# A change to a kernel

A Trainium2 kernel in raw Bass. Each change is traced through the code before it is run; then its result is given, and at the end why.

## The inputs

From the reference program:

~~~python
kernel_name = 'mk_gps_d1_gnn_r32_2ffeb4'
~~~

The reference program's inputs, by name, type and shape:

~~~text
x: float32 [512, 1024]
src: int32 [8192]
dst: int32 [8192]
L0_gnn_W_hh: float32 [2048, 1024]
L0_gnn_b_hh: float32 [1024]
L0_gnn_W_oo: float32 [2048, 1024]
L0_gnn_b_oo: float32 [1024]
L0_gnn_W_ho: float32 [2048, 1024]
L0_gnn_b_ho: float32 [1024]
L0_gnn_W_a: float32 [1024, 1]
L0_gnn_b_a: float32 [1]
L0_gnn_W_hn: float32 [2048, 1024]
L0_gnn_b_hn: float32 [1024]
L0_gnn_W_on: float32 [2048, 1024]
L0_gnn_b_on: float32 [1024]
L0_mix_w_qkv: float32 [1024, 3072]
L0_mix_b_qkv: float32 [3072]
L0_mix_w_proj: float32 [1024, 1024]
L0_mix_b_proj: float32 [1024]
L0_ffn_ln1_g: float32 [1024]
L0_ffn_ln1_b: float32 [1024]
L0_ffn_w1: float32 [128, 1024]
L0_ffn_b1: float32 [128]
L0_ffn_ln2_g: float32 [128]
L0_ffn_ln2_b: float32 [128]
L0_ffn_w2: float32 [1024, 128]
L0_ffn_b2: float32 [1024]
~~~

## The kernel

This version passes the check below. Parts that the changes do not touch are left out, as marked.

~~~python
import numpy as np
import concourse.bass as bass
from concourse import mybir
F32 = mybir.dt.float32
F32R = mybir.dt.float32r
BF16 = mybir.dt.bfloat16
FP16 = mybir.dt.float16
I32 = mybir.dt.int32
U32 = mybir.dt.uint32
ALU = mybir.AluOpType
ACT = mybir.ActivationFunctionType
AX = mybir.AxisListType
RMAX = bass.bass_isa.ReduceOp.max
RADD = bass.bass_isa.ReduceOp.add
P = 128
N = 512
D = 1024
# ... lines 18 to 20 left out
MT = N // P
KT = D // P
CW = 512
# ... lines 24 to 26 left out
E_HH, E_OO = 256, 1280
T_HO = (E - E_HH - E_OO) // P
T_OO = E_OO // P
T_RAW = T_HO + T_OO
NB = N // P
S_HO = T_HO + NB - 1
S_OO = T_OO + NB - 1
T_GATHERED = S_HO + S_OO
UT = T_GATHERED + E_HH // P
PLACE = 13
LN_EPS = 1e-5
ROUND = 12582912.0
# ... lines 39 to 51 stand in the diff
ROWS.update({c: [1, 2, 3] for c in (ON0, ON1, BON0, BON1)})
ROWS.update({c: [0, 1] for c in HH})
FIRST = {}
_n = 0
for _c in range(CHUNKS):
    FIRST[_c] = _n
# ... lines 58 to 64 left out
SLOTS = 5
LAG = 2
SECOND = 5
PACKED = 12
WORDS = (T_GATHERED + PACKED - 1) // PACKED
ADDED_HERE = list(range(T_GATHERED))
HEAD = 4
# ... lines 72 to 75 left out
       [("z", a, j) for a in range(2) for j in range(4)]
# ... lines 77 to 88 stand in the diff
    table_d = nc.dram_tensor("edge_tables", (2 * 2 * N, D), F32, kind="Internal").ap()
# ... lines 90 to 95 left out
        at = place[0]
# ... lines 97 to 99 left out
    def sb(name, shape, dt, at=None):
        size = int(np.prod(shape[1:])) * mybir.dt.size(dt)
        return nc.alloc_sbuf_tensor_at(name, shape, dt, offset=region(size) if at is None else at)
    xT_hi = sb("xT_hi", [P, KT, N], F32R)
    at_xT_lo = region(KT * N * 4)
    xT_lo = sb("xT_lo", [P, KT, N], F32R, at_xT_lo)
    A_raw = sb("A_raw", [P, NB, N], F32, at_xT_lo)
    raw = sb("w_raw", [P, 2, HALF], F32)
    at_w_hi = region(RING * HALF * 4)
    w_hi = sb("w_hi", [P, RING, HALF], F32R, at_w_hi)
# ... lines 110 to 121 left out
    xn_raw = sb("xn_raw", [P, MT, D], F32, at_b)
    top = sb("top", [P, MT, D], F32, at_b)
    q8 = [sb(f"q8_{m}", [P, D], BF16, at_b + 4096 * m) for m in range(MT)]
    q8T = [sb(f"q8T_{m}", [P, KT, P], BF16, at_b + 4096 * m + 2048) for m in range(MT)]
# ... lines 126 to 134 stand in the diff
    y2 = [sb(f"y2_{m}", [P, H], F32, at_stage + 1024 * m + 512) for m in range(MT)]
    at_big = region(32768 + 16384)
# ... lines 137 to 144 stand in the diff
    ho_values = sb("ho_values", [P, T_HO, 2, S_HO], FP16, at_big + 16384)
    oo_values = sb("oo_values", [P, T_OO, 2, S_OO], FP16, at_big + 16384 + 11456)
    xn_hi = [sb(f"xn_hi{k}", [P, MT, P], F32R, at_big + 4096 * k) for k in range(KT)]
    xn_lo = [sb(f"xn_lo{k}", [P, MT, P], F32R, at_big + 4096 * k + 2048) for k in range(KT)]
    x2 = sb("x2", [P, MT, D], F32, at_big)
    hbuf = sb("hbuf", [P, MT, D], F32, at_big + 16384)
    at_q = region(8192)
# ... lines 152 to 168 left out
    dst_sorted = sb("dst_sorted", [P, T_GATHERED], F32, at_q + 6400)
# ... lines 170 to 175 stand in the diff
    oT_hi = [sb(f"oT_hi{k}", [P, N], F32R, (at_b + 8192, at_big + 40960)[k // 4] + 2048 * (k % 4))
             for k in range(KT)]
    oT_lo = [sb(f"oT_lo{k}", [P, N], F32R, (at_q, at_b)[k // 4] + 2048 * (k % 4)) for k in range(KT)]
    at_kv = region(8192)
    feat_src_lo = sb("feat_src_lo", [P, KT, E_HH], F32R, at_kv)
# ... lines 181 to 187 stand in the diff
    b1_bc = sb("b1_bc", [P, H], F32, at_kv + 4096)
# ... lines 189 to 194 left out
    at_bhl = region(4096)
# ... lines 196 to 203 stand in the diff
    z0 = sb("z0", [P, KT, P], F32, at_bhl)
# ... lines 205 to 207 left out
    zeros = sb("zeros", [P, P], FP16)
# ... lines 209 to 212 left out
    src_f = sb("src_f", [P, UT], F32)
    dst_f = sb("dst_f", [P, UT], F32)
# ... lines 215 to 217 left out
    place_of = sb("place_of", [P, 1 + NB], F32)
    far_dst = sb("far_dst", [P, T_GATHERED], F32)
    dst_t = sb("dst_t", [P, P], FP16)
# ... lines 221 to 226 stand in the diff
    rden = sb("rden", [P, NB], F32)
    logit_hh = sb("logit_hh", [P, 2, 2], F32)
    logit = sb("logit", [P, UT], F32)
    mx_e = sb("max_of_edge", [P, UT], F32)
    ex = sb("ex", [P, UT], F32)
    ex16 = sb("ex16", [P, UT], FP16)
    ex_hi = sb("ex_hi", [P, UT], F32)
    ex_lo = sb("ex_lo", [P, UT], F32)
# ... lines 235 to 249 left out
    bank = [t[:, i, :] for t in (bank_low, bank_high) for i in range(NB)]
    def sem(name):
        return nc.alloc_semaphore(name)
# ... lines 253 to 268 left out
    w_lo_done = sem("w_lo_done")
    seeded = sem("seeded")
    prod_ready = sem("prod_ready")
    evac_done = sem("evac_done")
    stage_stored = [sem(f"stage_stored{s}") for s in range(2)]
# ... lines 274 to 290 left out
    row_added_here = sem("row_added_here")
    first_halves = sem("first_halves")
    edge_dot = sem("edge_dot")
# ... lines 294 to 306 left out
    oT_lo_done = sem("oT_lo_done")
    places_ready = sem("places_ready")
# ... lines 309 to 313 left out
    parts_ready = sem("parts_ready")
# ... lines 315 to 323 stand in the diff
    hot_lo_done = sem("hot_lo_done")
# ... lines 325 to 330 stand in the diff
    z_psum = sem("z_psum")
# ... lines 332 to 334 left out
    bhn1_loaded = sem("bhn1_loaded")
# ... lines 336 to 343 stand in the diff
    bot_evac = sem("bot_evac")
# ... lines 345 to 377 left out
# ... lines 378 to 384 stand in the diff
        for i in range(len(ROWS[c])):
            if c in HH:
                bank_of[c, i] = (4 if c in (HHT0, HHB0) else 6) + i
            else:
                b = bank_of[c, i] = turn % 4
                turn += 1
# ... lines 391 to 398 stand in the diff
        for i in range(len(ROWS[c])):
            if c == HHT0:
                key = (T4, 2)
            elif c == HHT1 or bank_free[c, i][0] < c - 1:
# ... lines 403 to 409 stand in the diff
        return seed_order.index((c, i)) + 1
    def seeds_to(c):
        return sum(len(ROWS[b]) for b in BIASED if b < c)
    def stored_no(c):
        return sum(len(ROWS[b]) for b in STORED if b < c)
# ... lines 415 to 417 left out
    def _(sp):
        def load_x(m):
            sp.dma_start(x_in[:, m, :], x[m]).then_inc(x_loaded[m], 16)
        def load_half(c, h):
            sp.dma_start(raw[:, h, :], wt[WEIGHTS[c], :, h * HALF:(h + 1) * HALF]).then_inc(raw_loaded[h], 16)
# ... lines 423 to 436 stand in the diff
# ... lines 437 to 439 left out
        sp.dma_start(w1_raw[:, :], w1).then_inc(w12_loaded, 16)
# ... lines 441 to 444 left out
        for m in range(MT):
            sp.wait_ge(xn_ready, m + 1)
            sp.dma_start(xn_d[m], xn[:, m, :]).then_inc(xn_stored, 16)
        def load_next(c, h):
            sp.wait_ge(w_lo_done, 2 * (c - 1) + h + 1)
            load_half(c, h)
# ... lines 451 to 460 stand in the diff
                n = TABLES.index(c)
                for m in range(MT):
                    store(m % 2, table_tiles[2 * (n // 4) + 1 - n % 4 // 2, m, :, (n % 2) * CW:(n % 2 + 1) * CW], was_read(c, m))
            elif c in STORED:
                dram = mix_d if c in (PR0, PR1) else top_d
                col = 0 if c in (HN0, ON0, PR0) else CW
                for i, m in enumerate(ROWS[c]):
# ... lines 468 to 482 stand in the diff
        sp.dma_start(g1_bc[:, :], ln1_g.partition_broadcast(P)).then_inc(bc_loaded, 16)
        sp.dma_start(bb1_bc[:, :], ln1_b.partition_broadcast(P)).then_inc(bc_loaded, 16)
        sp.dma_start(b2_bc[:, :], b2.partition_broadcast(P)).then_inc(bc_loaded, 16)
# ... lines 486 to 491 stand in the diff
        for j, m in enumerate(ORDER):
            sp.wait_ge(o_done, 2 * (j + 1))
            sp.dma_start(out[m], hbuf[:, m, :]).then_inc(out_stored, 16)
        sp.wait_ge(out_stored, 16 * MT)
    @block.gpsimd
    def _(pool):
# ... lines 498 to 546 left out
        for t in range(T_GATHERED + LAG):
# ... lines 548 to 561 left out
            if u >= 0 and u not in ADDED_HERE:
                s = u % SLOTS
# ... lines 564 to 573 stand in the diff
            src_c, dst_c = {"r1": (0, 1), "r2": (2, 3), "r3": (8, 9)}[which]
            pool.tensor_tensor(sm[:, dst_c, m:m + 1], sm[:, src_c, m:m + 1], nhalf[:, 0:1], ALU.pow).then_inc(rstd_done, 1)
        for n, (m, which) in enumerate(POWERS):
# ... lines 577 to 582 left out
    def _(act):
# ... lines 584 to 593 left out
        def step(ins):
            steps[0] += 1
            ins.then_inc(act_step, 1)
            act.wait_ge(act_step, steps[0])
        def hi_half(c, h):
            if h == 0:
                act.wait_ge(prod_ready, FIRST[c - 1] + HEAD)
            elif c == BON1:
                act.wait_ge(prod_ready, FIRST[BON0] + HEAD)
            else:
                act.wait_ge(first_halves, c)
            act.wait_ge(raw_loaded[h], 16 * (c + 1))
            act.activation(w_half(c, h)[0], raw[:, h, :], ACT.Copy).then_inc(w_hi_done, 1)
# ... lines 607 to 617 left out
        def evac_stage(n, slot, free, b):
            act.wait_ge(prod_ready, n + 1 + HEAD)
            if not (isinstance(free, int) and free == 0):
                act.wait_ge(stage_stored[slot], free)
            act.activation(stage[:, slot, :], bank[b][:, :], ACT.Copy).then_inc(evac_done, 1)
        def seed(c, i):
            for nc_, ni in seeds.get((c, i), ()):
                act.wait_ge(bias_loaded, 16 * (BIASED.index(nc_) + 1))
                if nc_ in HH:
                    act.wait_ge(hh_open, 1)
                else:
                    act.wait_ge(*was_read(*bank_free[nc_, ni]))
                act.activation(bank[bank_of[nc_, ni]][:, :], bias_bc[:, :], ACT.Copy).then_inc(seeded, 1)
                if (nc_, ni) == seed_order[seeds_to(nc_ + 1) - 1] and nc_ != BIASED[-1]:
                    act.wait_ge(seeded, seeds_to(nc_ + 1))
                    load_bias(BIASED.index(nc_) + 1)
# ... lines 634 to 680 left out
        def exponents():
            act.wait_ge(ex_asked, 1)
            act.activation(ex[:, :], ex[:, :], ACT.Exp).then_inc(ex_done, 1)
        def hot_tiles(first, end):
# ... lines 685 to 698 stand in the diff
            if c == T4:
                split_feat(0)
# ... lines 701 to 707 stand in the diff
            if c == T4:
# ... lines 709 to 716 left out
            if c == K1:
# ... lines 718 to 732 stand in the diff
                    hot_tiles(*HOT_BEFORE[c, i])
# ... lines 734 to 738 left out
                elif c in (V0, V1):
                    act.wait_ge(prod_ready, n + 1 + HEAD)
                    act.activation(vbuf[:, m, :, 0:P], bank[bank_of[c, i]][:, :].rearrange("p (j e) -> p j e", j=4), ACT.Copy).then_inc(evac_done, 1)
                elif c in (Q0, Q1):
# ... lines 743 to 749 stand in the diff
                if (c, i) in ((HN0, 0), (ON0, 0), (ON0, 2)):
# ... lines 751 to 777 stand in the diff
# ... lines 778 to 797 left out
    def _(dve):
        steps = [0]
        asked = [0]
        def step(ins):
            steps[0] += 1
            ins.then_inc(dve_step, 1)
            dve.wait_ge(dve_step, steps[0])
# ... lines 805 to 834 left out
        def lo_half(c, h):
            hi, lo = w_half(c, h)
            dve.wait_ge(w_hi_done, 2 * c + h + 1)
            dve.tensor_tensor(lo, raw[:, h, :], f32(hi), ALU.subtract).then_inc(w_lo_done, 1)
# ... lines 839 to 863 left out
        def place_edges():
# ... lines 865 to 873 left out
            for b in range(NB):
                for k, cols in enumerate((slice(0, T_HO), slice(T_HO, T_RAW))):
                    last = dve.scalar_tensor_tensor(out=placed[:, b, cols], in0=counted[:, b, cols], scalar=seg_offset[:, 2 * b + k:2 * b + k + 1],
# ... lines 877 to 885 left out
        def spread(ap, n, w):
            return ap.unsqueeze(2).broadcast_to([P, n, w])
        def along(ap, n, w):
            return ap.unsqueeze(1).broadcast_to([P, n, w])
# ... lines 890 to 898 left out
        def read_places():
# ... lines 900 to 910 left out
            for k, (first, w) in enumerate(((0, S_HO), (S_HO, S_OO))):
                cols, at = slice(first, first + w), 2 * first
                dve.tensor_copy(src_f[:, cols], bank[6][:, at:at + w])
                dve.tensor_scalar(src_row[:, cols], bank[6][:, at:at + w], float(2 * k * N), None, ALU.add).then_inc(idx_ready, 1)
                step(dve.tensor_scalar(dst_sorted[:, cols], bank[6][:, at + w:at + 2 * w], 1.0, None, ALU.mult))
# ... lines 916 to 921 stand in the diff
            step(dve.tensor_tensor(digits, digits, along(weight4[:, :], WORDS, PACKED), ALU.mult))
# ... lines 923 to 974 left out
        def load_blocks():
            block_words.clear()
            for first in range(0, WORDS, 3):
                _, values = nc.values_load_multi_w_load_instructions(block_i[0:1, first:first + 3], engines=[mybir.EngineType.DVE],
                                                                     min_val=0, max_val=4 ** PACKED - 1)
                block_words.extend(values)
        def block_of(t):
            return (block_words[t // PACKED] >> (2 * (t % PACKED))) & (NB - 1)
# ... lines 983 to 1073 left out
        def reduce_maxima():
# ... lines 1075 to 1077 left out
            step(dve.tensor_tensor(rest[:, :], least[:, :], parts[:, :, 0], ALU.subtract))
# ... lines 1079 to 1102 stand in the diff
            step(dve.scalar_tensor_tensor(out=ex[:, :], in0=logit[:, :], scalar=ba_sb[:, 0:1], in1=mx_e[:, :], op0=ALU.add, op1=ALU.add))
            dve.tensor_scalar(ex[:, :], ex[:, :], 0.0, None, ALU.min).then_inc(ex_asked, 1)
# ... lines 1105 to 1145 stand in the diff
# ... lines 1146 to 1155 left out
                    add_kq("q", 1, j)
# ... lines 1157 to 1167 stand in the diff
                hh_logits(0, 0)
# ... lines 1169 to 1180 left out
            if c == Q0:
# ... lines 1182 to 1213 stand in the diff
            for c in range(2):
                q = 2 * j + c
                cols = slice(c * CW, (c + 1) * CW)
# ... lines 1217 to 1223 stand in the diff
                ins = dve.bn_stats(stats[:, m, c, :], x2[:, m, cols])
# ... lines 1225 to 1319 left out
    def _(pe):
# ... lines 1321 to 1331 left out
        def split_product(dest, pairs, start, stop):
            last = None
            for i, (lh, ll, rh, rl) in enumerate(pairs):
                last_one = stop and i == len(pairs) - 1
                pe.matmul(dest, lh, rh, start=start and i == 0, stop=False, skip_group_check=True)
                pe.matmul(dest, lh, rl, start=False, stop=False, skip_group_check=True)
                last = pe.matmul(dest, ll, rh, start=False, stop=last_one, skip_group_check=True)
            return last
# ... lines 1340 to 1363 left out
        def chunk_product(c, lhs, before=None):
            for h in range(2):
                pe.wait_ge(w_lo_done, 2 * c + h + 1)
                for i, m in enumerate(ROWS[c]):
# ... lines 1368 to 1388 left out
                        open_banks()
# ... lines 1390 to 1398 stand in the diff
            pe.wait_ge(feat_gathered, 64)
# ... lines 1400 to 1436 left out
        def transpose_maxima():
# ... lines 1438 to 1441 left out
            for b in range(NB):
                ins = pe.transpose(bank[4][:, b * P:(b + 1) * P], run[:, b * P:(b + 1) * P], ident[:, :])
            ins.then_inc(run_psum, 1)
        def load_blocks():
            _, words = nc.values_load_multi_w_load_instructions(block_i[0:1, :], engines=[mybir.EngineType.PE], min_val=0, max_val=4 ** PACKED - 1)
# ... lines 1447 to 1490 stand in the diff
            pe.wait_ge(wq_done, 2)
# ... lines 1492 to 1541 left out
        for c in range(BON0):
# ... lines 1543 to 1550 left out
# ... lines 1551 to 1580 stand in the diff
# ... lines 1581 to 1605 left out
        def bottom(j, c):
# ... lines 1607 to 1609 left out
            if ORDER[j] == 0:
# ... lines 1611 to 1619 left out
# ... lines 1620 to 1627 stand in the diff
# ... lines 1628 to 1703 left out
~~~

## The check

Each version is built for the chip and then run in the instruction-level simulator with its race detector on. The run must end, and the outputs must be finite and agree with the reference within bounds. A version can fail by a data race, a semaphore race, a deadlock, NaN or inf, wrong values, a read of memory that it has not written, or a refusal by the build. The simulator fills memory that was never written with NaN and refuses most reads of bytes that still belong to an earlier tile.

## Change 1, to the kernel above

~~~diff
--- before.py
+++ after.py
@@ -39,13 +39,13 @@
 FAR = 2.0 ** 110
 NONE = 3.0e38
 T0, T1, T2, T3, T4, HHT0, T5, HHB0, T6, HHT1, T7, HHB1 = range(12)
-(K0, V0, K1, V1, Q0, Q1, HN0, ON0, PR0, PR1, HN1, ON1, BON0, BON1, BHN0, BHN1) = range(12, 28)
+(K0, V0, K1, V1, Q0, Q1, HN0, ON0, PR0, PR1, ON1, HN1, BON0, BON1, BHN0, BHN1) = range(12, 28)
 CHUNKS = 28
 TABLES = [T0, T1, T2, T3, T4, T5, T6, T7]
-WEIGHTS = [2, 3, 0, 1, 6, 8, 7, 9, 4, 10, 5, 11, 12, 14, 16, 17, 18, 19, 13, 20, 22, 23, 15, 21, 24, 25, 26, 27]
+WEIGHTS = [2, 3, 0, 1, 6, 8, 7, 9, 4, 10, 5, 11, 12, 14, 16, 17, 18, 19, 13, 20, 22, 23, 21, 15, 24, 25, 26, 27]
 BIAS_ROW = {T2: 0, T3: 1, T6: 2, T7: 3, HHT0: 4, HHT1: 5, K0: 6, HN0: 7, V0: 8, HN1: 9, K1: 10, V1: 11, ON0: 12, ON1: 13, PR0: 14, PR1: 15}
 BIASED = sorted(BIAS_ROW)
-STORED = TABLES + [HN0, ON0, PR0, PR1, HN1, ON1]
+STORED = TABLES + [HN0, ON0, PR0, PR1, ON1, HN1]
 HH = (HHT0, HHB0, HHT1, HHB1)
 ROWS = {c: list(range(MT)) for c in range(CHUNKS)}
 ROWS.update({c: [0] for c in (HN0, HN1, BHN0, BHN1)})
@@ -77,12 +77,17 @@
 ATTEND = {(HN0, 1, 0): [(0, 0), (0, 1)], (ON0, 0, 0): [(0, 2), (0, 3)], (ON0, 1, 0): [(1, 0), (1, 1)], (ON0, 1, 2): [(1, 2), (1, 3)]}
 DEN8 = {(Q1, 1, 0): 0, (ON0, 0, 1): 1}
 KV_AT = {(K1, 0, 0): 0, (Q0, 0, 0): 1}
-MAX_AT, LOOKUP_AT = (PR1, 0, 3), (PR1, 1, 3)
-A_AT = {(ON1, 0, 1): (0, 3), (ON1, 0, 2): (3, 8), (ON1, 1, 0): (8, 13), (ON1, 1, 1): (13, 18), (ON1, 1, 2): (18, 24)}
-A_LATER = 24
-HOT_BEFORE = {(ON1, 0): (0, 8), (ON1, 1): (8, 13), (ON1, 2): (13, 18)}
+MAX_AT = (PR1, 1, 2)
+LOOKUP_AT = {(PR1, 1, 3): (0, 6), (ON1, 0, 0): (6, 12), (ON1, 0, 1): (12, 19)}
+A_AT = {(ON1, 1, 0): (0, 6), (ON1, 1, 1): (6, 12)}
+A_LATER = 12
+HOT_BEFORE = {(ON1, 0): (0, 8), (ON1, 1): (8, 12)}
 MASKS = 8
-HOT = 8
+HOT = 16
+SOURCES = 12
+HOT_T = 6
+WIDE = NB * 3
+HELD = CW // WIDE
 GROUP = 4
 def build(nc, x, src, dst, wt, bias_rows, bq, w_a, b_a, ln1_g, ln1_b, w1, b1, ln2_g, ln2_b, w2, b2, out):
     xn_d = nc.dram_tensor("xn_scratch", (MT, P, D), F32, kind="Internal").ap()
@@ -126,9 +131,7 @@
     at_edge = region(4096 + 2048)
     wa_bc = sb("wa_bc", [P, D], F32, at_edge)
     other = sb("other_node", [P, MASKS, P], BF16, at_edge + 4096)
-    hot_src = sb("hot_src", [P, 4, N], FP16, at_edge)
     hot_dst = sb("hot_dst", [P, 2, GROUP * P], FP16, at_edge + 4096)
-    hot_T = sb("hot_T", [P, 2, N], BF16, at_edge + 4096)
     at_stage = region(4096)
     stage = sb("stage", [P, 2, CW], F32, at_stage)
     y1 = [sb(f"y1_{m}", [P, H], F32, at_stage + 1024 * m) for m in range(MT)]
@@ -137,8 +140,12 @@
     x_in = sb("x_in", [P, MT, D], F32, at_big)
     xn = sb("xn", [P, MT, D], F32, at_big + 16384)
     rows = sb("gathered_rows", [P, SLOTS, D], F32, at_big)
-    dst_bc = sb("dst_bc", [P, UT * P], FP16, at_big)
     dst_rows = sb("gathered_dst", [P, SECOND, D], F32, at_big + SLOTS * 4096)
+    dst_bc = sb("dst_bc", [P, UT * P], FP16, at_big + SLOTS * 4096)
+    hot_T = sb("hot_T", [P, HOT_T, N], BF16, at_big + 8192)
+    in_tile = sb("block_in_tile", [P, T_GATHERED, NB], F32, at_big)
+    sums = sb("block_sums", [P, T_GATHERED, NB], F32, at_big + 2048)
+    hot_src = [sb(f"hot_src{i}", [P, N], FP16, at_edge + 1024 * i if i < 4 else at_big + 40960 + 1024 * (i - 4)) for i in range(SOURCES)]
     last_hi = sb("last_w_hi", [P, HALF], F32R, at_big + 32768)
     last_lo = sb("last_w_lo", [P, HALF], F32R, at_big + 40960)
     hot_place = sb("hot_place", [P, T_RAW, P], FP16, at_big)
@@ -170,6 +177,8 @@
     block_f = sb("block_f", [P, WORDS * PACKED], F32, at_q + 6688)
     src_raw = sb("src_raw", [P, ET], F32, at_q + 6976)
     dst_raw = sb("dst_raw", [P, ET], F32, at_q + 7232)
+    hot_hi = sb("hot_hi", [P, HOT, P], FP16, at_q)
+    hot_lo = sb("hot_lo", [P, HOT, P], FP16, at_q + 4096)
     AT_hi = sb("AT_hi", [P, MT, N], F32R, at_q)
     g1_bc = sb("g1_bc", [P, D], F32, at_q)
     bb1_bc = sb("bb1_bc", [P, D], F32, at_q + 4096)
@@ -181,7 +190,6 @@
     tmp = sb("tmp", [P, 2, N], F32, at_kv)
     before16 = sb("before16", [P, P], FP16, at_kv)
     ones16 = sb("ones16", [P, P], FP16, at_kv + 256)
-    x_part = sb("x_part", [P, MT, CW], F32, at_kv)
     kvb = sb("kvb", [P, KT, P], F32, at_kv + 4096)
     AT_lo = sb("AT_lo", [P, MT, N], F32R, at_kv)
     b2_bc = sb("b2_bc", [P, D], F32, at_kv)
@@ -196,8 +204,6 @@
     bias_bc = sb("bias_bc", [P, CW], F32, at_bhl)
     at_run = region(4096)
     run = sb("running_min", [P, N], F32, at_run)
-    hot_hi = sb("hot_hi", [P, HOT, P], FP16, at_run)
-    hot_lo = sb("hot_lo", [P, HOT, P], FP16, at_run + 2048)
     iota = sb("iota", [P, N], FP16)
     ks8 = sb("ks8", [P, KT * 8], F32)
     rz = sb("rz", [P, N], F32, at_run + 2048)[64:72, :]
@@ -221,6 +227,8 @@
     least = sb("least", [P, NB], F32)
     rest = sb("rest", [P, NB], F32)
     parts = sb("parts", [P, NB, 3], BF16)
+    block_16 = sb("block_of_tile", [P, T_GATHERED], FP16)
+    node_row = sb("node_row", [P, NB], I32)
     block_w = sb("block_w", [P, WORDS], F32)
     block_i = sb("block_i", [P, WORDS], I32)
     den = sb("den", [P, NB], F32)
@@ -315,9 +323,11 @@
     hot_T_done = sem("hot_T_done")
     hot_T_used = sem("hot_T_used")
     mx_read = sem("mx_read")
+    marked = sem("marked")
     hh_open = sem("hh_open")
     ex_asked = sem("ex_asked")
     ex_done = sem("ex_done")
+    ex_split = sem("ex_split")
     hot_dst_done = sem("hot_dst_done")
     hot_src_done = sem("hot_src_done")
     hot_done = sem("hot_done")
@@ -325,6 +335,7 @@
     hot_used = sem("hot_used")
     A_psum = sem("A_psum")
     A_copied = sem("A_copied")
+    A_copied_here = sem("A_copied_here")
     AT_psum = sem("AT_psum")
     A_hi_done = sem("A_hi_done")
     A_lo_done = sem("A_lo_done")
@@ -336,8 +347,7 @@
     xnr_loaded = sem("xnr_loaded")
     xn_hi_done = sem("xn_hi_done")
     xn_lo_done = sem("xn_lo_done")
-    x_part_loaded = sem("x_part_loaded")
-    x_added = sem("x_added")
+    x_summed = [sem(f"x_summed{m}") for m in range(MT)]
     mix_loaded = [sem(f"mix_loaded{m}") for m in range(MT)]
     top_loaded = sem("top_loaded")
     bc_loaded = sem("bc_loaded")
@@ -378,7 +388,7 @@
     def use_of(kind, a, j):
         return USES.index((kind, a, j))
     def evac_no(c, i):
-        return FIRST[c] + i + 1 - sum(len(ROWS[b]) for b in HH + (PR0, PR1) if b < c)
+        return FIRST[c] + i + 1 - sum(len(ROWS[b]) for b in HH if b < c)
     bank_of, bank_free, owner = {}, {}, {}
     turn = 0
     for c in range(BON0):
@@ -391,8 +401,6 @@
                 bank_free[c, i] = owner.get(b)
                 owner[b] = (c, i)
     def was_read(c, i):
-        if c in (PR0, PR1):
-            return x_added, MT * (c == PR1) + i + 1
         return evac_done, evac_no(c, i) + HEAD
     seeds = {}
     for c in BIASED:
@@ -403,7 +411,7 @@
                 key = (c - 1, -1)
             else:
                 pc, pi = bank_free[c, i]
-                key = (c - 1, len(ROWS[pc]) if pc in (PR0, PR1) else pi)
+                key = (c - 1, pi)
             seeds.setdefault(key, []).append((c, i))
     seed_order = [row for key in sorted(seeds) for row in seeds[key]]
     def seed_no(c, i):
@@ -423,14 +431,6 @@
         def store(slot, dram, ready):
             sp.wait_ge(*ready)
             sp.dma_start(dram, stage[:, slot, :]).then_inc(stage_stored[slot], 16)
-        def load_x_part(c):
-            col = 0 if c == PR0 else CW
-            if c == PR0:
-                sp.wait_ge(oT_lo_done, KT)
-            else:
-                sp.wait_ge(x_added, MT)
-            for m in range(MT):
-                sp.dma_start(x_part[:, m, :], x[m, :, col:col + CW]).then_inc(x_part_loaded, 16)
         load_x(0)
         load_half(0, 0)
         load_x(1)
@@ -451,10 +451,8 @@
         for c in range(BON0):
             if c < ON1:
                 load_next(c + 2, 0)
-            if c in (PR0, PR1):
-                load_x_part(c)
-            if c == HN1:
-                sp.wait_ge(prod_ready, FIRST[HN1] + HEAD)
+            if c == ON1:
+                sp.wait_ge(prod_ready, FIRST[ON1] + HEAD)
                 for m in range(MT):
                     sp.dma_start(xn_raw[:, m, :], xn_d[m]).then_inc(xnr_loaded, 16)
             if c in TABLES:
@@ -468,15 +466,18 @@
                     store((stored_no(c) + i) % 2, dram[m, :, col:col + CW], was_read(c, i))
             if c < ON1:
                 load_next(c + 2, 1)
-        for c in (BON1, BHN0):
-            for h in range(2):
-                load_next(c, h)
+            if c == ON1:
+                load_next(BON0, 0)
+                load_next(BON0, 1)
         for s in range(2):
-            sp.wait_ge(stage_stored[s], 16 * (stored_no(ON1 + 1) // 2))
+            sp.wait_ge(stage_stored[s], 16 * (stored_no(HN1 + 1) // 2))
         sp.wait_ge(xn_lo_done, KT)
         for m in range(MT):
             sp.dma_start(top[:, m, :], top_d[m]).then_inc(top_loaded, 16)
+        load_next(BON1, 0)
         for m in range(MT):
+            if m == 2:
+                load_next(BON1, 1)
             sp.wait_ge(z_psum, m + 1)
             sp.dma_start(x2[:, m, :], mix_d[m]).then_inc(mix_loaded[m], 16)
         sp.wait_ge(z_psum, KT)
@@ -486,6 +487,8 @@
         sp.dma_start(b1_bc[:, :], b1.partition_broadcast(P)).then_inc(bc_loaded, 16)
         sp.dma_start(g2_bc[:, :], ln2_g.partition_broadcast(P)).then_inc(bc_loaded, 16)
         sp.dma_start(bb2_bc[:, :], ln2_b.partition_broadcast(P)).then_inc(bc_loaded, 16)
+        for h in range(2):
+            load_next(BHN0, h)
         for h in range(2):
             sp.wait_ge(prod_ready, FIRST[BON0] + 5 + HEAD)
             sp.dma_start(bhn1[:, h, :], wt[BHN1, :, h * HALF:(h + 1) * HALF]).then_inc(bhn1_loaded, 16)
@@ -564,10 +567,16 @@
                 pool.wait_ge(src_landed[s], 16 * (u // SLOTS + 1))
                 gather(u, rows[:, s, :], dst_row, dst_landed[s], ALU.add)
         pool.wait_ge(dst_stored, 16)
-        pool.wait_ge(edge_dot, T_GATHERED)
+        pool.wait_ge(row_added_here, T_GATHERED)
         flat = dst_d.rearrange("t e -> (t e)")
         for i, (a, b) in enumerate(((0, 24), (24, 48), (48, UT))):
             pool.dma_start(dst_bc[:, a * P:b * P], flat[a * P:b * P].partition_broadcast(P)).then_inc(dst_loaded[i], 16)
+        for m in range(MT):
+            pool.wait_ge(mix_loaded[m], 16)
+            pool.indirect_dma_start(
+                x2[:, m, :], None, x.rearrange("m p d -> (m p) d"),
+                bass.IndirectOffsetOnAxis(ap=node_row[:, m:m + 1].bitcast(U32), axis=0), compute_op=ALU.add,
+            ).then_inc(x_summed[m], 16)
         def power(n):
             pool.wait_ge(rstd_asked, n + MT + 1)
             m, which = POWERS[n]
@@ -685,14 +694,17 @@
             for t in range(first, end):
                 if t < T_GATHERED:
                     at, s, w = hot_dst[:, t // GROUP % 2, t % GROUP * P:(t % GROUP + 1) * P], t % HOT, 1
+                    if t == 0:
+                        act.wait_ge(ex_split, 1)
+                        act.wait_ge(prod_ready, FIRST[ON1] + HEAD)
                     if t % GROUP == 0:
                         act.wait_ge(hot_dst_done, t // GROUP + 1)
                     if t >= HOT:
                         act.wait_ge(hot_used, t + 1 - HOT)
                 else:
-                    at, s, w = hot_dst[:, t % 2, :], NB * (t % 2), NB
+                    at, s, w = hot_dst[:, (T_GATHERED // GROUP + t - T_GATHERED) % 2, :], NB * (1 + t - T_GATHERED), NB
                     act.wait_ge(hot_dst_done, T_GATHERED // GROUP + t - T_GATHERED + 1)
-                    act.wait_ge(hot_used, t - 1 if t == T_GATHERED + 1 else T_GATHERED)
+                    act.wait_ge(hot_used, T_GATHERED - HOT + NB * (2 + t - T_GATHERED))
                 hi = hot_hi[:, s:s + w, :].rearrange("p w n -> p (w n)")
                 act.activation(hi, at, ACT.Copy, scale=ex_hi[:, t:t + 1]).then_inc(hot_done, 1)
         for c in range(BON0):
@@ -701,7 +713,7 @@
             if c == ON0:
                 for j in range(2, 4):
                     attend(0, j)
-            if c != ON1:
+            if c < ON1:
                 hi_half(c + 1, 0)
             if c == T0:
                 transposed_hi(3)
@@ -718,15 +730,18 @@
                 copy_kv(0)
             if c == Q0:
                 copy_kv(1)
-            if c != ON1:
+            if c < ON1:
                 hi_half(c + 1, 1)
             if c >= T4:
                 masks(c + 1, 1)
             if c == T4:
                 split_feat(1)
-            if c == PR1:
+            if c == HN1:
+                break
+            seed(c, -1)
+            if c == ON1:
+                hi_half(HN1, 0)
                 exponents()
-            seed(c, -1)
             for i, m in enumerate(ROWS[c]):
                 n = FIRST[c] + i
                 if (c, i) in HOT_BEFORE:
@@ -743,7 +758,7 @@
                     a = int(c == Q1)
                     pair = 4 * a + i
                     positive_part(c, i, use_of("q", a, i), qT[a][:, i, :], neg=nbq[:, pair:pair + 1], pos=bq_sb[:, pair:pair + 1])
-                elif c in STORED and c not in (PR0, PR1):
+                elif c in STORED:
                     s = stored_no(c) + i
                     evac_stage(n, s % 2, 16 * (s // 2), bank_of[c, i])
                 seed(c, i)
@@ -751,27 +766,30 @@
                     a, j = int(c == ON0), 2 * int((c, i) == (ON0, 2))
                     attend(a, j)
                     attend(a, j + 1)
-            if c in (PR0, PR1):
-                seed(c, len(ROWS[c]))
-        hot_tiles(A_AT[ON1, 1, 2][0], UT)
-        act.wait_ge(xnr_loaded, 16 * MT)
         act.wait_ge(hot_T_used, T_GATHERED // GROUP + 2)
-        for k in range(KT):
-            act.activation(xn_hi[k][:, :, :], xn_raw[:, :, k * P:(k + 1) * P], ACT.Copy).then_inc(xn_hi_done, 1)
+        for t in range(HOT_BEFORE[ON1, 1][1], UT):
+            hot_tiles(t, t + 1)
+            if t == HOT_BEFORE[ON1, 1][1] + 11:
+                hi_half(HN1, 1)
+                act.wait_ge(xnr_loaded, 16 * MT)
+            if t >= UT - 4 * KT and (t - UT) % 4 == 0:
+                k = KT + (t - UT) // 4
+                act.activation(xn_hi[k][:, :, :], xn_raw[:, :, k * P:(k + 1) * P], ACT.Copy).then_inc(xn_hi_done, 1)
         hi_half(BON0, 0)
-        hi_half(BON0, 1)
         act.wait_ge(A_psum, 1)
-        for b in range(NB):
+        for b in range(0, NB, 2):
             act.activation(A_raw[:, b, :], bank[4 + b][:, :], ACT.Copy, accum_out=den[:, b:b + 1]).then_inc(A_copied, 1)
-        hi_half(BON1, 0)
-        hi_half(BON1, 1)
+        evac_stage(FIRST[HN1], stored_no(HN1) % 2, 16 * (stored_no(HN1) // 2), bank_of[HN1, 0])
         for s in range(MT):
             act.wait_ge(AT_psum, s + 1)
             act.activation(AT_hi[:, s, :], bank[s][:, :], ACT.Copy).then_inc(A_hi_done, 1)
+        hi_half(BON0, 1)
         for k in range(KT):
             act.wait_ge(z_psum, k + 1)
             act.activation(xT_hi[:, k, :], bank[4 + k % 4][:, :], ACT.Copy).then_inc(z_hi_done, 1)
             act.activation(z0[:, k, :], bank[4 + k % 4][:, 0:P], ACT.Copy).then_inc(z0_done, 1)
+            if k in (4, 6):
+                hi_half(BON1, int(k == 6))
         def copy_qT(j):
             act.wait_ge(qT_psum, j + 1)
             act.activation(q8T[ORDER[j]][:, :, :].rearrange("p k h -> p (k h)"), bank[4][:, :].bitcast(BF16), ACT.Copy).then_inc(qT_done, 1)
@@ -916,6 +934,9 @@
                 dve.tensor_scalar(dst_row[:, cols], dst_sorted[:, cols], 1.0, float((2 * k + 1) * N - 1), ALU.max, ALU.add).then_inc(idx_ready, 1)
             dve.scalar_tensor_tensor(out=dst_f[:, 0:T_GATHERED], in0=block_f[:, 0:T_GATHERED], scalar=-float(P), in1=dst_sorted[:, :],
                                      op0=ALU.mult, op1=ALU.add).then_inc(idx_ready, 1)
+            step(dve.tensor_copy(block_16[:, :], block_f[:, 0:T_GATHERED]))
+            dve.wait_ge(places_ready, 2)
+            dve.tensor_copy(node_row[:, :], place_of[:, 1:1 + NB])
             digits = block_f[:, :].rearrange("p (w i) -> p w i", i=PACKED)
             dve.wait_ge(idx_ready, 5)
             dve.tensor_scalar(far_dst[:, :], dst_f[:, 0:T_GATHERED], -FAR, None, ALU.mult).then_inc(idx_ready, 1)
@@ -1079,24 +1100,34 @@
             step(dve.tensor_copy(parts[:, :, 1], rest[:, :]))
             step(dve.tensor_tensor(rest[:, :], rest[:, :], parts[:, :, 1], ALU.subtract))
             dve.tensor_copy(parts[:, :, 2], rest[:, :]).then_inc(parts_ready, 1)
-        def look_up():
-            dve.wait_ge(places_ready, 2)
+        def look_up(first, end):
             groups = T_GATHERED // GROUP
-            for g in range(groups + 2):
+            for g in range(first, end):
                 if g * GROUP in (0, 24, 48):
                     dve.wait_ge(dst_loaded[g * GROUP // 24], 16)
-                if g >= 2:
-                    dve.wait_ge(hot_T_used, g - 1)
+                if g >= HOT_T:
+                    dve.wait_ge(hot_T_used, g - HOT_T + 1)
                 if g < groups:
-                    dve.tensor_scalar(hot_T[:, g % 2, :], dst_bc[:, g * N:(g + 1) * N], place_of[:, 0:1], None, ALU.is_equal).then_inc(hot_T_done, 1)
+                    dve.tensor_scalar(hot_T[:, g % HOT_T, :], dst_bc[:, g * N:(g + 1) * N], place_of[:, 0:1], None, ALU.is_equal).then_inc(hot_T_done, 1)
                 else:
                     for half in range(2):
                         b = 2 * (g - groups) + half
-                        ins = dve.tensor_scalar(hot_T[:, g % 2, half * E_HH:(half + 1) * E_HH], dst_bc[:, T_GATHERED * P:UT * P],
+                        ins = dve.tensor_scalar(hot_T[:, g % HOT_T, half * E_HH:(half + 1) * E_HH], dst_bc[:, T_GATHERED * P:UT * P],
                                                 place_of[:, 1 + b:2 + b], None, ALU.is_equal)
                     ins.then_inc(hot_T_done, 1)
+        def mark_blocks():
+            dve.tensor_tensor(in_tile[:, :, :], along(iota[:, 0:NB], T_GATHERED, NB), spread(block_16[:, :], T_GATHERED, NB), ALU.is_equal).then_inc(marked, 1)
+        def read_maxima():
+            groups = T_GATHERED // GROUP
+            dve.wait_ge(marked, 1)
+            for n, (first, end) in enumerate(((0, HELD), (HELD, T_GATHERED))):
+                dve.wait_ge(hot_T_used, end // GROUP + 1 if n == 0 else groups)
+                ins = dve.tensor_reduce(sums[:, first:end, :], bank[5 + n][:, 0:(end - first) * WIDE].rearrange("p (t b i) -> p t b i", b=NB, i=3), AX.X, ALU.add)
+            step(ins)
+            step(dve.tensor_tensor(sums[:, :, :], sums[:, :, :], in_tile[:, :, :], ALU.mult))
+            dve.tensor_reduce(mx_e[:, 0:T_GATHERED], sums[:, :, :], AX.X, ALU.add)
             dve.wait_ge(hot_T_used, groups + 2)
-            dve.tensor_reduce(mx_e[:, :], bank[5][:, 0:3 * UT].rearrange("p (t i) -> p t i", i=3), AX.X, ALU.add).then_inc(mx_read, 1)
+            dve.tensor_reduce(mx_e[:, T_GATHERED:UT], bank[7][:, 0:6].rearrange("p (t i) -> p t i", i=3), AX.X, ALU.add).then_inc(mx_read, 1)
             dve.wait_ge(mx_read, 1)
         def exponents():
             step(dve.tensor_scalar(mx_e[:, :], mx_e[:, :], ba_sb[:, 0:1], None, ALU.subtract))
@@ -1105,41 +1136,43 @@
             dve.wait_ge(ex_done, 1)
             step(dve.tensor_copy(ex16[:, :], ex[:, :]))
             step(dve.tensor_copy(ex_hi[:, :], ex16[:, :]))
-            step(dve.tensor_tensor(ex_lo[:, :], ex[:, :], ex_hi[:, :], ALU.subtract))
-        def hot_group(g):
+            dve.tensor_tensor(ex_lo[:, :], ex[:, :], ex_hi[:, :], ALU.subtract).then_inc(ex_split, 1)
+            dve.wait_ge(ex_split, 1)
+        def hot_targets(g):
             first = g * GROUP
             if g >= 2:
                 dve.wait_ge(hot_done, GROUP * (g - 1))
-                dve.wait_ge(hot_used, GROUP * (g - 1))
+                dve.wait_ge(hot_lo_done, g - 1)
             dve.tensor_tensor(hot_dst[:, g % 2, :].rearrange("p (t n) -> p t n", n=P), along(one_up, GROUP, P),
                               spread(dst_f[:, first:first + GROUP], GROUP, P), ALU.is_equal).then_inc(hot_dst_done, 1)
+        def hot_remainders(g):
+            first = g * GROUP
             dve.wait_ge(hot_dst_done, g + 1)
+            if g == 0:
+                dve.wait_ge(prod_ready, FIRST[ON1] + HEAD)
+            if first >= HOT:
+                dve.wait_ge(hot_used, first + GROUP - HOT)
             dve.tensor_tensor(hot_lo[:, first % HOT:first % HOT + GROUP, :], hot_dst[:, g % 2, :].rearrange("p (t n) -> p t n", n=P),
                               spread(ex_lo[:, first:first + GROUP], GROUP, P), ALU.mult).then_inc(hot_lo_done, 1)
-            for t in range(first, first + GROUP):
-                hot_source(t)
         def hot_source(t):
-            if t >= 4:
-                dve.wait_ge(hot_used, t - 3)
-            dve.tensor_scalar(hot_src[:, t % 4, :], iota[:, :], src_f[:, t:t + 1], None, ALU.is_equal).then_inc(hot_src_done, 1)
+            if t == 4:
+                dve.wait_ge(prod_ready, FIRST[ON1] + HEAD)
+            if t >= SOURCES:
+                dve.wait_ge(hot_used, t + 1 - SOURCES)
+            dve.tensor_scalar(hot_src[t % SOURCES][:, :], iota[:, :], src_f[:, t:t + 1], None, ALU.is_equal).then_inc(hot_src_done, 1)
         def hot_hh():
             for t in range(T_GATHERED, UT):
-                dve.wait_ge(hot_done, T_GATHERED if t == T_GATHERED else T_GATHERED - GROUP)
-                dve.wait_ge(hot_lo_done, T_GATHERED // GROUP + t - T_GATHERED)
-                dve.tensor_scalar(hot_dst[:, t % 2, :], iota[:, :], dst_f[:, t:t + 1], None, ALU.is_equal).then_inc(hot_dst_done, 1)
-                dve.wait_ge(hot_used, T_GATHERED)
-                dve.tensor_scalar(hot_lo[:, NB * (t % 2):NB * (t % 2) + NB, :].rearrange("p w n -> p (w n)"), iota[:, :], dst_f[:, t:t + 1],
+                u = t - T_GATHERED
+                dve.wait_ge(hot_done, T_GATHERED - GROUP * (1 - u))
+                dve.wait_ge(hot_lo_done, T_GATHERED // GROUP - 1 + u)
+                dve.tensor_scalar(hot_dst[:, (T_GATHERED // GROUP + u) % 2, :], iota[:, :], dst_f[:, t:t + 1], None, ALU.is_equal).then_inc(hot_dst_done, 1)
+                dve.wait_ge(hot_used, T_GATHERED - HOT + 2 * NB + NB * u)
+                s = NB * (1 + u)
+                dve.tensor_scalar(hot_lo[:, s:s + NB, :].rearrange("p w n -> p (w n)"), iota[:, :], dst_f[:, t:t + 1],
                                   ex_lo[:, t:t + 1], ALU.is_equal, ALU.mult).then_inc(hot_lo_done, 1)
                 hot_source(t)
-        def add_x(c, i):
-            s, b = stored_no(c) + i, bank_of[c, i]
-            dve.wait_ge(prod_ready, FIRST[c] + i + 1 + HEAD)
-            dve.wait_ge(x_part_loaded, 16 * MT * (1 + int(c == PR1)))
-            dve.wait_ge(stage_stored[s % 2], 16 * (s // 2))
-            dve.tensor_tensor(stage[:, s % 2, :], bank[b][:, :], x_part[:, i, :], ALU.add).then_inc(x_added, 1)
-        for c in range(T4, ON1 + 1):
-            if c != HN1:
-                lo_half(c, 1)
+        for c in range(T4, ON1):
+            lo_half(c, 1)
             if c == ON0:
                 for j in range(4):
                     attend(0, j)
@@ -1157,11 +1190,7 @@
             if c == PR0:
                 for j in range(4):
                     attend(1, j)
-            if c in (PR1, HN1):
-                for i in range(MT):
-                    add_x(PR0 if c == PR1 else PR1, i)
-            if c != ON1:
-                lo_half(c + 1, 0)
+            lo_half(c + 1, 0)
             if c == T4:
                 split_feat(1)
             if c == T7:
@@ -1182,32 +1211,50 @@
                 spread_ks(1)
             if c == PR1:
                 catch_up()
+                lo_half(ON1, 1)
+                mark_blocks()
                 reduce_maxima()
-                lo_half(HN1, 1)
-                look_up()
+                look_up(0, 19)
+                for t in range(GROUP):
+                    hot_source(t)
+                hot_targets(0)
+                hot_targets(1)
+                read_maxima()
                 exponents()
-            if c == HN1:
-                hot_group(0)
-        for g in range(1, T_GATHERED // GROUP):
-            hot_group(g)
+        for g in range(T_GATHERED // GROUP):
+            if g >= 2:
+                hot_targets(g)
+            hot_remainders(g)
+            if g >= 1:
+                for t in range(g * GROUP, (g + 1) * GROUP):
+                    hot_source(t)
+            if g in (10, 13):
+                lo_half(HN1, int(g == 13))
         hot_hh()
         for k in range(KT):
             dve.wait_ge(xn_hi_done, k + 1)
             dve.tensor_tensor(xn_lo[k][:, :, :], xn_raw[:, :, k * P:(k + 1) * P], f32(xn_hi[k][:, :, :]), ALU.subtract).then_inc(xn_lo_done, 1)
-        lo_half(BON0, 0)
-        lo_half(BON0, 1)
+        dve.wait_ge(A_psum, 1)
+        for b in range(1, NB, 2):
+            dve.tensor_copy(A_raw[:, b, :], bank[4 + b][:, :]).then_inc(A_copied_here, 1)
         for s in range(MT):
             dve.wait_ge(A_hi_done, s + 1)
             dve.tensor_tensor(AT_lo[:, s, :], bank[s][:, :], f32(AT_hi[:, s, :]), ALU.subtract).then_inc(A_lo_done, 1)
-        dve.wait_ge(A_copied, NB)
+        dve.wait_ge(A_copied, NB // 2)
+        dve.wait_ge(A_copied_here, NB // 2)
+        for b in range(1, NB, 2):
+            ins = dve.tensor_reduce(den[:, b:b + 1], A_raw[:, b, :], AX.X, ALU.add)
+        step(ins)
         step(dve.tensor_scalar(rden[:, :], den[:, :], 1e-30, None, ALU.max))
         step(dve.reciprocal(rden[:, :], rden[:, :]))
         for k in range(KT):
             dve.wait_ge(z_hi_done, k + 1)
             dve.wait_ge(z0_done, k + 1)
             dve.tensor_tensor(xT_lo[:, k, :], bank[4 + k % 4][:, :], f32(xT_hi[:, k, :]), ALU.subtract).then_inc(z_lo_done, 1)
-            if k in (1, 4):
-                lo_half(BON1, int(k == 4))
+            if k in (0, 2):
+                lo_half(BON0, int(k == 2))
+            if k in (5, 7):
+                lo_half(BON1, int(k == 7))
         dve.wait_ge(top_loaded, 16 * MT)
         def finish_rows(j):
             m = ORDER[j]
@@ -1217,7 +1264,7 @@
                 dve.wait_ge(prod_ready, FIRST[BON0] + q + 1 + HEAD)
                 dve.scalar_tensor_tensor(out=top[:, m, cols], in0=bank[q % 3][:, :], scalar=rden[:, m:m + 1], in1=top[:, m, cols],
                                          op0=ALU.mult, op1=ALU.add).then_inc(bot_evac, 1)
-                dve.wait_ge(mix_loaded[m], 16)
+                dve.wait_ge(x_summed[m], 16)
                 dve.wait_ge(bot_evac, q + 1)
                 step(dve.scalar_tensor_tensor(out=x2[:, m, cols], in0=top[:, m, cols], scalar=0.0, in1=x2[:, m, cols],
                                               op0=ALU.max, op1=ALU.add))
@@ -1390,9 +1437,10 @@
                     if (c, h, i) == (K0, 1, 0):
                         transpose_dst()
                     if (c, h, i) == MAX_AT:
+                        matrix_words.extend(load_blocks())
                         transpose_maxima()
-                    if (c, h, i) == LOOKUP_AT:
-                        look_up()
+                    if (c, h, i) in LOOKUP_AT:
+                        look_up(*LOOKUP_AT[c, h, i])
                     if (c, h, i) in A_AT:
                         matrix_tiles(*A_AT[c, h, i])
         def transpose_feat(side):
@@ -1447,44 +1495,45 @@
             return words
         def block_of(words, t):
             return (words[t // PACKED] >> (2 * (t % PACKED))) & (NB - 1)
-        def look_up():
-            words = load_blocks()
-            pe.wait_ge(parts_ready, 1)
+        def look_up(first, end):
             groups = T_GATHERED // GROUP
-            for g in range(groups):
+            if first == 0:
+                pe.wait_ge(parts_ready, 1)
+            for g in range(first, min(end, groups)):
                 pe.wait_ge(hot_T_done, g + 1)
                 for t in range(g * GROUP, (g + 1) * GROUP):
-                    at = hot_T[:, g % 2, t % GROUP * P:(t % GROUP + 1) * P]
-                    last = pe.matmul(bank[5][:, 3 * t:3 * t + 3], at, parts[:, bass.ds(block_of(words, t), 1), :].rearrange("p b i -> p (b i)"),
+                    at = hot_T[:, g % HOT_T, t % GROUP * P:(t % GROUP + 1) * P]
+                    col = t % HELD * WIDE
+                    last = pe.matmul(bank[5 + t // HELD][:, col:col + WIDE], at, parts[:, :, :].rearrange("p b i -> p (b i)"),
                                      start=True, stop=True, skip_group_check=True)
                 last.then_inc(hot_T_used, 1)
-            pe.wait_ge(hot_T_done, groups + 2)
-            for u in range(2):
-                t = T_GATHERED + u
-                for b in range(NB):
-                    at = hot_T[:, (groups + b // 2) % 2, b % 2 * E_HH + u * P:b % 2 * E_HH + (u + 1) * P]
-                    last = pe.matmul(bank[5][:, 3 * t:3 * t + 3], at, parts[:, b, :], start=b == 0, stop=b == NB - 1, skip_group_check=True)
-                last.then_inc(hot_T_used, 1)
+            if end > groups:
+                pe.wait_ge(hot_T_done, groups + 2)
+                for u in range(2):
+                    col = 3 * u
+                    for b in range(NB):
+                        at = hot_T[:, (groups + b // 2) % HOT_T, b % 2 * E_HH + u * P:b % 2 * E_HH + (u + 1) * P]
+                        last = pe.matmul(bank[7][:, col:col + 3], at, parts[:, b, :], start=b == 0, stop=b == NB - 1, skip_group_check=True)
+                    last.then_inc(hot_T_used, 1)
         matrix_words = []
         def matrix_tiles(first, end):
             if first == 0:
                 pe.wait_ge(mx_read, 1)
                 for b in range(NB):
                     pe.matmul(bank[4 + b][:, :], zeros[:, :], iota[:, :], start=True, stop=True)
-                matrix_words.extend(load_blocks())
             for t in range(first, end):
                 pe.wait_ge(hot_src_done, t + 1)
                 pe.wait_ge(hot_done, t + 1)
                 pe.wait_ge(hot_lo_done, t // GROUP + 1 if t < T_GATHERED else T_GATHERED // GROUP + t - T_GATHERED + 1)
                 if t < T_GATHERED:
                     out = bank_high[:, bass.ds(block_of(matrix_words, t), 1), :].rearrange("p b n -> p (b n)")
-                    pe.matmul(out, hot_hi[:, t % HOT, :], hot_src[:, t % 4, :], start=False, stop=True, skip_group_check=True)
-                    pe.matmul(out, hot_lo[:, t % HOT, :], hot_src[:, t % 4, :], start=False, stop=True, skip_group_check=True).then_inc(hot_used, 1)
+                    pe.matmul(out, hot_hi[:, t % HOT, :], hot_src[t % SOURCES][:, :], start=False, stop=True, skip_group_check=True)
+                    pe.matmul(out, hot_lo[:, t % HOT, :], hot_src[t % SOURCES][:, :], start=False, stop=True, skip_group_check=True).then_inc(hot_used, 1)
                 else:
                     for b in range(NB):
-                        s = NB * (t % 2) + b
-                        pe.matmul(bank[4 + b], hot_hi[:, s, :], hot_src[:, t % 4, :], start=False, stop=True, skip_group_check=True)
-                        last = pe.matmul(bank[4 + b], hot_lo[:, s, :], hot_src[:, t % 4, :], start=False, stop=True, skip_group_check=True)
+                        s = NB * (1 + t - T_GATHERED) + b
+                        pe.matmul(bank[4 + b], hot_hi[:, s, :], hot_src[t % SOURCES][:, :], start=False, stop=True, skip_group_check=True)
+                        last = pe.matmul(bank[4 + b], hot_lo[:, s, :], hot_src[t % SOURCES][:, :], start=False, stop=True, skip_group_check=True)
                     last.then_inc(hot_used, 1)
         def transpose_mlp_weights():
             pe.wait_ge(hh_read, 2)
@@ -1551,30 +1600,34 @@
             if c == HHB0:
                 pe.wait_ge(feat_lo_done, 8)
             lhs = {PR0: oT, PR1: oT, HHT0: feat_src, HHT1: feat_src, HHB0: feat_dst, HHB1: feat_dst}.get(c, xT)
+            if c == HN1:
+                matrix_tiles(A_LATER, UT)
+                pe.matmul(bank[7][:, :], zeros[:, :], iota[:, :], start=False, stop=True, skip_group_check=True).then_inc(A_psum, 1)
             if c == T0:
                 first_chunk()
             else:
                 chunk_product(c, lhs, (lambda k: pe.wait_ge(oT_lo_done, k + 1)) if c == PR0 else None)
             if c == HHB1:
                 transpose_mlp_weights()
-        matrix_tiles(A_LATER, UT)
-        pe.matmul(bank[7][:, :], zeros[:, :], iota[:, :], start=False, stop=True, skip_group_check=True).then_inc(A_psum, 1)
         pe.wait_ge(evac_done, evac_no(ON1, 2) + HEAD)
-        pe.wait_ge(evac_done, evac_no(HN1, 0) + HEAD)
-        for b in range(NB):
-            pe.wait_ge(A_copied, b + 1)
-            for s in range(MT):
+        pe.wait_ge(A_copied, NB // 2)
+        pe.wait_ge(A_copied_here, NB // 2)
+        for s in range(MT):
+            if s == bank_of[HN1, 0]:
+                pe.wait_ge(evac_done, evac_no(HN1, 0) + HEAD)
+            for b in range(NB):
                 last = pe.transpose(bank[s][:, b * P:(b + 1) * P], A_raw[:, b, s * P:(s + 1) * P], ident[:, :])
-                if b == NB - 1:
-                    last.then_inc(AT_psum, 1)
-        pe.wait_ge(A_lo_done, MT)
+            last.then_inc(AT_psum, 1)
         for k in range(KT):
             if k >= 4:
                 pe.wait_ge(z_lo_done, k - 3)
                 pe.wait_ge(z0_done, k - 3)
             pe.wait_ge(xn_lo_done, k + 1)
-            pairs = [(xn_hi[k][:, s, :], xn_lo[k][:, s, :], AT_hi[:, s, :], AT_lo[:, s, :]) for s in range(MT)]
-            split_product(bank[4 + k % 4][:, :], pairs, True, True).then_inc(z_psum, 1)
+            for s in range(MT):
+                pe.wait_ge(A_lo_done, s + 1)
+                pair = (xn_hi[k][:, s, :], xn_lo[k][:, s, :], AT_hi[:, s, :], AT_lo[:, s, :])
+                last = split_product(bank[4 + k % 4][:, :], [pair], s == 0, s == MT - 1)
+            last.then_inc(z_psum, 1)
         def up(j):
             m = ORDER[j]
             pe.wait_ge(q_ready, j + 1)
@@ -1620,8 +1673,8 @@
                 last.then_inc(prod_ready, 1)
                 return
             chunk = (BON0, BON1)[c]
-            pe.wait_ge(w_lo_done, 2 * (chunk + 1))
             for h in range(2):
+                pe.wait_ge(w_lo_done, 2 * chunk + h + 1)
                 last = half_product(q % 3, chunk, h, ORDER[j], xT, h == 0, h == 1,
                                     (lambda k: pe.wait_ge(z_lo_done, k + 1)) if q == 0 else None)
             last.then_inc(prod_ready, 1)
~~~

### Trace

1. Hunks in order.
- Constants: ON1 becomes chunk 22 and HN1 chunk 23; WEIGHTS[22:24] and STORED follow. MAX_AT, LOOKUP_AT, A_AT, A_LATER and HOT_BEFORE move; HOT=16, SOURCES=12, HOT_T=6, WIDE=12, HELD=42.
- Buffers: dst_bc moves to at_big+20480, hot_T to at_big+8192; in_tile and sums are new in at_big; hot_src becomes 12 tiles in at_edge and at_big+40960; hot_hi/hot_lo move to at_q; x_part goes; block_16 and node_row are new.
- Semaphores: marked, ex_split, A_copied_here, x_summed[m] added; x_part_loaded and x_added removed.
- evac_no, was_read and seeds: PR0/PR1 are now evacuated by ACT.
- SP: no x_part loads; xn_raw load at ON1; BON0, BON1 and BHN0 loads reordered.
- Pool: waits row_added_here, then adds x into x2 by indirect DMA.
- ACT: new hot-tile order, xn_hi interleaved, A copies split with DVE, HN1 evacuated after the A copies.
- DVE: block marks, lookup in three banks, split hot groups, A copies of b=1,3, moved lo_half calls.
- PE: lookup in pieces, HN1's product after the A matrix, AT transposes per s, per-half waits in bottom.

2. Sizes. ho_values takes 11440 bytes with S_HO = T_HO+3. T_HO=52 gives 52*2*55*2=11440, S_OO=13, T_GATHERED=68, UT=70 and 17 groups. That matches `look_up(0, 19)` = groups+2. WEIGHTS[22]=21 is the old ON1 entry and WEIGHTS[23]=15 the old HN1 entry, so weights follow the names.

3. Lookup banks. t=41 uses bank 5 columns 492..503; t=42 begins bank 6; t=67 ends at column 312; the hh sums use bank 7 columns 0..5. Does DVE read a bank PE still writes? Bank 5 is read after hot_T_used>=11 (tiles 0..43), bank 6 after 17, bank 7 after 19. PE has left each bank by then. hot_T slot reuse: g=17 uses slot 5, last used by g=11, and waits `g - HOT_T + 1` = 12. Correct.

4. Lookup progress. DVE finishes lo_half(ON1,0) and lo_half(ON1,1) before `look_up(0, 19)`, so PE can enter ON1 and consume groups 6..18 there. ON1's seeds are keyed (PR1, i) and HN1's bank 3 seed (ON1, -1); both are issued by ACT. No cycle appears.

5. Hot tiles. ACT t=16 reuses slot 0 and waits hot_used>=1. Source 12 reuses slot 0 and waits 1. hot_remainders(4) waits 4. ACT issues 0..7 before evacuating (ON1,0) and 8..11 before (ON1,1); PE consumes 0..5 and 6..11 in ON1's second half. Tile 68 takes slots 4..7, last held by tiles 52..55, and waits hot_used>=60; tile 69 takes 8..11 and waits 64. hot_dst slots for 68 and 69 are 1 and 0, with hot_done>=64 and >=68. These counts hold.

6. Do the moved buffers clobber live data? hot_hi/hot_lo cover oT_lo[0..3] in at_q, and hot_src[4..11] covers oT_hi[4..7]; each first write waits `prod_ready, FIRST[ON1] + HEAD`, which is PR1 finished. xn_hi covers hot_T, and ACT waits hot_T_used>=19 first. dst_bc lies on dst_rows and waits row_added_here>=68; the add's body is left out, so its output buffer is not visible.

7. x sum. node_row is an integer copy of place_of[:,1:5], written by DVE long before Pool's row_added_here wait. Pool waits mix_loaded[m], adds into x2[:,m,:] and signals x_summed[m], which DVE waits for. The accumulate therefore has its plain load completed first, which the Trainium skill's DMA page requires for accumulating DMAs. The producer of places_ready is left out.

8. HN1 moved behind the matrix. PE now does, at c == HN1:
`matrix_tiles(A_LATER, UT)`
`pe.matmul(bank[7][:, :], zeros ...).then_inc(A_psum, 1)`
and only then `chunk_product(c, lhs, ...)`, with lhs from `.get(c, xT)`, thus xT for HN1. split_product takes high and low parts of the left side, so HN1 row 0 reads xT_hi and xT_lo at columns 0..127 for every k.
What else occupies xT_lo? `xT_lo = sb("xT_lo", [P, KT, N], F32R, at_xT_lo)` and `A_raw = sb("A_raw", [P, NB, N], F32, at_xT_lo)`. A_raw is 8192 bytes and covers xT_lo k=0..3: A_raw[:, b, 0:128] is exactly the block HN1 reads as k=b.

9. When is A_raw written? ACT, after its hot tiles: `hi_half(BON0, 0)`, `act.wait_ge(A_psum, 1)`, then `activation(A_raw[:, b, :], bank[4 + b] ...)` for b=0,2. DVE: `dve.wait_ge(A_psum, 1)`, then tensor_copy into A_raw b=1,3. Is there any wait on HN1's product ahead of these?
- hi_half(BON0,0) waits `prod_ready, FIRST[HN1] + HEAD`: ON1 finished, HN1 not started.
- Its raw_loaded[0] wait leads to SP's load_next(BON0,0), which waits w_lo_done for HN1 half 0, a DVE event, not a PE read.
- DVE's preceding xn_lo loop waits xn_hi_done, an ACT event.
- ACT's `evac_stage(FIRST[HN1], ...)`, the first wait for HN1's product, comes after ACT's A copies.
So A_psum is the newest PE event either writer has seen, and it precedes HN1's reads in PE's order.

10. Size of the overlap: when A_psum rises, PE has HN1's first-half split matmuls ahead of it, while ACT writes all of A_raw b=0 (xT_lo k=0) and DVE b=1 (xT_lo k=1) at once. The engines synchronise only by semaphores, as the Trainium skill's overview says, so nothing orders PE's read of xT_lo against these writes. In the old order every xT product preceded A_psum on PE, and that edge protected the alias; moving HN1 behind A_psum loses it.

11. Remaining places. AT transposes wait A_copied>=2, A_copied_here>=2 and the evacuations (bank 3 for HN1 at s=3). z products wait A_lo_done s+1. lo_half order HN1, BON0, BON1 matches the w_lo_done counts. stage_stored ends at 16*24 per slot. No stall shows.

12. Weighing: the printed waits keep progress and slots sound. The one definite defect is the unordered write of A_raw by ACT and DVE over xT_lo that HN1's matmuls read. It exists on every schedule as a missing edge, so the detector is expected to report it before any value is compared. The unseen dst_rows and places_ready lines are lesser risks. Forecast: a data race in SBUF.

Verdict before the run: it fails with a data race (chance of passing: 6 in 100).

### Result

The version failed with a data race.

~~~text
RaceCondition: Single-core race (core 0)
WRITE(A_raw_51) without proper synchronization with prior op READ(xT_lo_50) which is PE instruction #2341, but this WRITE is only synchronized with PE instructions through #2338.
Prior Instruction I-8163 :  PE Matmult out=[dt.float32@bank_low_set+1536:[[2048, 128], [1, 512]]] in=[dt.float32r@w_hi_53_set+2048:[[6144, 128], [1, 512]], dt.float32r@xT_lo_50_set:[[4096, 128], [1, 128]]] start_tensor_calc=False stop_tensor_calc=False tile_size=(128, 128) tile_position=(0, 0) 
Current Instruction I-2112 : ACT Activation wait:S[A_psum]>=1 out=[dt.float32@A_raw_51_set:[[2048, 128], [1, 512]], dt.float32@den_220_set:[[4, 128], [1, 1]]] in=[dt.float32@bank_high_set:[[2048, 128], [1, 512]], 0, 1, 0] func=ActivationFunctionType.Copy  update:S[A_copied]++1
~~~

## Trying a fix

Steps 8 to 10 found this. PE matmul #2341, HN1's product in bank 3, reads `xT_lo` from its start, which `A_raw` covers. The ACT copy waits `A_psum`, covering PE only through #2338. Raising `A_psum` after the product orders both ACT's and DVE's writers.

~~~diff
--- before.py
+++ after.py
@@ -1603,9 +1603,10 @@
             if c == HN1:
                 matrix_tiles(A_LATER, UT)
-                pe.matmul(bank[7][:, :], zeros[:, :], iota[:, :], start=False, stop=True, skip_group_check=True).then_inc(A_psum, 1)
             if c == T0:
                 first_chunk()
             else:
                 chunk_product(c, lhs, (lambda k: pe.wait_ge(oT_lo_done, k + 1)) if c == PR0 else None)
+            if c == HN1:
+                pe.matmul(bank[7][:, :], zeros[:, :], iota[:, :], start=False, stop=True, skip_group_check=True).then_inc(A_psum, 1)
             if c == HHB1:
                 transpose_mlp_weights()
~~~

`A_psum` now follows every HN1 read of `xT_lo` and all matrix tiles, so both copiers are ordered. HN1 needs only its two weight halves and bank 3's seed, all supplied before either engine waits for `A_psum`; its evacuation still follows. No count or size changes, and adding zero to bank 7 is harmless. The risk left is a second fault behind the first, in the moved buffers or in left-out lines such as the row additions. A pass is likelier than not. Chance of passing: 77 in 100.

The patched version passed the check.

The run confirms that raising `A_psum` after HN1's product closes the race and that nothing deadlocks; the patched version was not run on a chip. The patch cures the fault but adds more order than needed: `A_raw` covers blocks k=0..3, while its copies now wait for the reads of k=4..7 too. Their overlap with HN1's product is given up. Waits on `prod_ready` for HN1's product before both engines' copies would also order them, with the same extra order; that was not run.

## Why change 1 failed

The rule, which the message applies to ACT's write and PE's read, is that one engine's write must be synchronised past every earlier read of its bytes by another engine. The overview page agrees that engines synchronise only through semaphores. Before the change `A_psum` followed the whole chunk loop on PE, so that increment protected the alias. ACT also ran `hi_half(BON0, 1)`, with its wait on `first_halves`, before its copies; the change moves that call behind them. The increments of `first_halves` are in left-out lines. A chip would be exposed too: ACT or DVE could overwrite blocks of `xT_lo` before PE reads them. Actual corruption there is not run.

The trace in hindsight. Steps 8 to 10 decided it, with the right cause.

Step 10 is false in "every xT product preceded A_psum on PE": `bottom` also passes `xT` to `half_product` after it, on contents rebuilt from z. What preceded `A_psum` were the products of the chunk loop.

The other numbers recount correctly: 68 gathered tiles, 19 lookup groups, waits of 12, 60 and 64, and 48 stored tiles, hence 16·24 per slot.

Steps 6 and 7 left `dst_rows` and `places_ready` to left-out lines, and step 7's "long before" also needs the unseen increments of `row_added_here`. The patched version's pass settles these doubts for the simulator only.

To carry over. When a product is moved behind a semaphore increment on its engine, list the buffers it reads and check every alias whose writer uses that increment as its only evidence that the reads are over.
